# A change to a kernel

A Trainium2 kernel in raw Bass. Each change is traced through the code before it is run; then its result is given, and at the end why.

## The inputs

From the reference program:

~~~python
kernel_name = 'mk_macaron_d1_jaxref_r8_beb9ea'
_drawn_inputs = setup_inputs
def setup_inputs(seed: int=0):
    np.random.seed(seed)
    _w = jnp.asarray
    def _L0_attn_setup():
        import jax, jax.numpy as jnp
        import numpy as np
        D_MODEL = 128
        N_HEAD = 16
        HEAD_DIM = D_MODEL // N_HEAD
        EPS = 1e-06
        B, T = (4, 128)
        def _eml(x, agg, eps=EPS):
            return jnp.log(jnp.abs(x) + eps) - jnp.log(agg + eps)
        def _split_heads(t):
            b, s, _ = t.shape
            return t.reshape(b, s, N_HEAD, HEAD_DIM).transpose(0, 2, 1, 3)
        key = jax.random.key(seed)
        k0, k1, k2, k3 = jax.random.split(key, 4)
        x = jax.random.normal(k0, (B, T, D_MODEL), dtype=jnp.float32)
        bound = 0.1 / np.sqrt(D_MODEL)
        w_qkv = jax.random.uniform(k1, (3 * D_MODEL, D_MODEL), jnp.float32, -bound, bound)
        w_ky = jax.random.uniform(k2, (D_MODEL, D_MODEL), jnp.float32, -bound, bound)
        w_proj = jax.random.uniform(k3, (D_MODEL, D_MODEL), jnp.float32, -bound, bound)
        return {'x': x, 'w_qkv': w_qkv, 'w_ky': w_ky, 'w_proj': w_proj}
    _L0_attn_in = _L0_attn_setup()
    def _L0_ffn_setup():
        import jax, jax.numpy as jnp
        import numpy as np
        S, N, D, F, E = (256, 8, 128, 512, 8)
        STD = 0.02
        key = jax.random.key(seed)
        ks = jax.random.split(key, 5)
        x = jax.random.normal(ks[0], (S, N, D), dtype=jnp.float32)
        Wg = jax.random.normal(ks[1], (E, D), dtype=jnp.float32) * STD
        W1 = jax.random.normal(ks[2], (E, F, D), dtype=jnp.float32) * STD
        b1 = jnp.zeros((E, F), dtype=jnp.float32)
        W2 = jax.random.normal(ks[3], (E, D, F), dtype=jnp.float32) * STD
        b2 = jnp.zeros((E, D), dtype=jnp.float32)
        return {'x': x, 'Wg': Wg, 'W1': W1, 'b1': b1, 'W2': W2, 'b2': b2}
    _L0_ffn_in = _L0_ffn_setup()
    _d = {'L0_attn_x': _L0_attn_in['x'], 'L0_attn_w_qkv': _L0_attn_in['w_qkv'], 'L0_attn_w_ky': _L0_attn_in['w_ky'], 'L0_attn_w_proj': _L0_attn_in['w_proj'], 'L0_ffn_Wg': _L0_ffn_in['Wg'], 'L0_ffn_W1': _L0_ffn_in['W1'], 'L0_ffn_b1': _L0_ffn_in['b1'], 'L0_ffn_W2': _L0_ffn_in['W2'], 'L0_ffn_b2': _L0_ffn_in['b2']}
    _x0 = _d['L0_attn_x']
    _d['L0_attn_x'] = jax.random.normal(jax.random.fold_in(jax.random.key(seed), 1), (4, 512, 128), dtype=_x0.dtype)
    del _x0
    return _d
def setup_inputs(seed=0):
    import zlib
    import numpy as np
    out = dict(_drawn_inputs(seed))
    spreads = {'L0_ffn_b1': (0.0, 0.8), 'L0_ffn_b2': (0.0, 0.457)}
    factors = {'L0_attn_w_qkv': 8.0,
     'L0_attn_w_ky': 8.0,
     'L0_attn_w_proj': 8.0,
     'L0_ffn_Wg': 2.965,
     'L0_ffn_W1': 5.925,
     'L0_ffn_W2': 5.367}
    for name, (base, spread) in spreads.items():
        noise = np.random.default_rng([zlib.crc32(name.encode()), seed]).standard_normal(out[name].shape)
        drawn = base * np.exp(spread * noise) if base else spread * noise
        out[name] = jnp.asarray(drawn.astype(out[name].dtype))
    for name, factor in factors.items():
        out[name] = (out[name] * factor).astype(out[name].dtype)
    return out
~~~

## The kernel

This version passes the check below. Parts that the changes do not touch are left out, as marked.

~~~python
import numpy as np
import concourse.bass as bass
from concourse import mybir
from contextlib import ExitStack
P = 128
NT = 16
NB, TB = 4, 4
SEQ = TB * P
E, F = 8, 512
FC = F // P
W1_W = F + FC
RING = 4
FETCHED, FASTER = 4, 7
NS = NT + E - 1
H, HD = 16, 8
HP = H // 2
TERMS = 3
Q_TERMS = (0, 0, 1, 1, 0, 2, 1, 2)
K_TERMS = (0, 1, 0, 1, 2, 0, 2, 1)
PRODUCTS = len(Q_TERMS)
KROWS = HD * PRODUCTS
SQRT, EXP_AND_LN, GELU = 3, 6, 10
EPS = 1e-6
LN_EPS = 1e-5
SCALE = float(1.0 / np.sqrt(HD))
CLIP = 15.0 / SCALE
MASKED = -3.0e4
STEPS = NB * HP
LAG = HP + 4
SEG_J = ((0,), (3, 1), (2,))
SEG_N = (512, 512, 256)
SEG_MASK = (128, 0, 128)
Y_TILES = (((3, 0),), ((2, 0), (0, 384)), ((1, 0),))
Y_N = (512, 512, 256)
Y_MASK = (0, 128, 256)
Y_EXPS = (2, 6, 8)
QUAD = 32
PJ_BANK = 4
SLOTS = (slice(0, 2), slice(2, 4), slice(4, 6))
TWO_SLOTS = LAG
AV_BANK = 6
QV_BANK = 6
WEIGH_TILES = (0, 1, 3, 2)
AO_COL = 256
J_OFF = {0: 0, 3: 512, 1: 640, 2: 1024}
HEAD_W = 1280
STACK_DMAS = 16 * PRODUCTS
A_AT = HP - 1
R_AT = A_AT + 1
Q_AT = R_AT + 1
C_AT = LAG + HP - 1
V_AT = C_AT + 1
N_AT = LAG + HP + 1
T_AT = N_AT + 1
P_AT = T_AT + 1
X_AT = P_AT + 1
END_STEP = (NB - 1) * HP + X_AT + 2
LN_PARTS = ((0, 0, 2), (0, 2, 4), (1, 0, 1), (1, 1, 4), (2, 0, 3), (2, 3, 4))
PROJECTIONS = ((0, 0), (1, 0), (2, 0), (0, 1), (1, 1), (2, 1), (0, 2), (0, 3), (1, 2), (1, 3), (2, 2), (2, 3))
STACKS = ((0, 1), (1, 2), (2, 3), (3, 4), (4, 5), (5, 6), (6, 8), (8, 10), (10, 12))
FIRST_PROJECTIONS = 3
FIRST_ROWS = 2
LN_EARLY = (NB - 1) * HP + N_AT
TURN_AT = ((NB - 1) * HP + Q_AT + 8, (NB - 1) * HP + Q_AT + 9, STEPS + LAG - 1, (NB - 1) * HP + X_AT)
ROUTE_TILES = ((0, 8), (8, 16)), ((0, 8), (8, 16))
SCORE_BANKS, RANK_BANKS, INDEX_BANK, COEF_BANK = ((2, 3), (3, 2)), ((4, 5), (5, 4)), 2, 3
DVE_ROWS = 11
TURN_BANK = ((0, 1, 0, 1), (0, 1, 0, 7), (7, 7, 0, 1))
def part_no(r, i):
    return r * len(ROUTE_TILES[0]) + i + 1
def leaving(v):
    return v - 3 if v % 2 == 1 and 0 <= v - 3 < STEPS else None
def fills_before(s):
    return 3 * min(s, STEPS) + 3 * max(0, min(s - LAG, STEPS))
def a_fill(s, g):
    return fills_before(s) + (2 * g + 1 if s >= LAG else g)
def b_fill(v, g):
    return fills_before(v + LAG) + (2 * g if v + LAG < STEPS else g)
def slot(n):
    return n % 2 if n < 3 * TWO_SLOTS else (n + 2) % 3
def ao_fill(v):
    return b_fill(v, 2) if v < STEPS else fills_before(v + LAG)
HEADS_IN = {ao_fill(v): leaving(v) + 2 for v in range(STEPS + 3) if leaving(v) is not None}
def build(nc, x_in, wattn_in, wg_in, w1_in, w2_in, b2_in, out):
    f32, bf16, u32, i32 = mybir.dt.float32, mybir.dt.bfloat16, mybir.dt.uint32, mybir.dt.int32
    ALU, ACT, AX = mybir.AluOpType, mybir.ActivationFunctionType, mybir.AxisListType.X
    ds = bass.ds
    ctx = ExitStack()
    with ctx:
        def sb(name, shape, dt=f32):
            return ctx.enter_context(nc.sbuf_tensor(name, shape, dt))
        def sem(name):
            return ctx.enter_context(nc.semaphore(name))
        X = sb("X", [P, NT, P])
# ... lines 95 to 99 left out
        REM = R1[:, 4096:5120].rearrange("p (r n) -> p r n", r=2)
        WB = R1[:, 0:5120].rearrange("p (r n) -> p r n", r=2)
        QP3 = R1[:, 5120:5888].bitcast(bf16).rearrange("p (t n) -> p t n", t=TERMS)
        AOT = R1[:, 5888:6400]
        AO = R1[:, 6400:6976].rearrange("p (i h c) -> p i h c", i=TB, h=H)
        NUM = R1[:, 6976:7488].rearrange("p (i h c) -> p i h c", i=TB, h=H)
        OT = R1[:, 7488:8000]
        QREM = OT
# ... lines 108 to 112 left out
        VS = R2[:, HEAD_W:1536].rearrange("p (k h c) -> p k h c", k=2, h=H)
# ... lines 114 to 116 left out
        QS, YS, KS = stacks[:, 0], stacks[:, 1], stacks[:, 2]
        XSF = R3[:, 0:NT * 2 * P]
        XS = XSF.rearrange("p (t d) -> p t d", t=NT)
        XT = R3[:, 18048:18048 + NT * P]
        TC = R3[:, 20992:20992 + NT * TERMS * NS // 2].bitcast(bf16)\
# ... lines 122 to 124 left out
        RH = R3[:, 22528:23552].bitcast(bf16).rearrange("p (n r) -> p n r", n=NT)
        TH = R3[:, 23552:23552 + NT * NT // 2].bitcast(bf16).rearrange("p (n t) -> p n t", n=NT)
        TI = R3[:, 23680:23680 + NT * NT].bitcast(bf16).rearrange("p (n k t) -> p n k t", n=NT, k=2)
        SH = R3[:, 23936:23936 + NT * NS // 2].bitcast(bf16).rearrange("p (n s) -> p n s", n=NT)
        HT = R3[:, 8960:9984].rearrange("p (r n) -> p r n", r=2)
# ... lines 130 to 146 left out
        QT = sb("QT", [P, NT, P])
        VF = sb("V", [P, NT * H * (HD + 1) + QUAD])
        V = VF[:, 0:NT * H * (HD + 1)].rearrange("p (n h c) -> p n h c", n=NT, h=H)
        QPS = sb("QPS", [P, 2, HP, SEQ], bf16)
        QB = QPS[:, 0, :, :].rearrange("p q n -> p (q n)")[:, 0:TERMS * 2 * SEQ]\
            .rearrange("p (t n) -> p t n", t=TERMS)
        LATE = R1[:, 5888:7424].bitcast(bf16).rearrange("p (t n) -> p t n", t=TERMS)
        SP3 = (LATE, R2B[:, 0], R2B[:, 2], QB, LATE, R2B[:, 0])
        CL3 = sb("CL3", [P, 2, SEQ])
        CL = [CL3] + [R2[:, 1536 + a:1536 + a + 2 * n].rearrange("p (r n) -> p r n", r=2)
                      for a, n in ((0, 4 * P), (8 * P, 2 * P))]
        WA = sb("WA", [P, 5, P])
        WH = sb("WH", [P, 2, P])
        WG = sb("WG", [P, E])
        WC = sb("WC", [P, E])
# ... lines 162 to 165 left out
        MA = sb("MA", [P, SEQ + P])
        MB = sb("MB", [P, 5 * P], i32)
        utri = sb("utri", [P, P], bf16)
        onesb = sb("onesb", [P, P], bf16)
        em8 = sb("em8", [P, E])
        rows = sb("rows", [P, P], bf16)
# ... lines 172 to 184 left out
        PS = ctx.enter_context(nc.psum_tensor("PS", [P, 8, 512], f32))
        rows_d = nc.dram_tensor("rows_d", (NT * P, 2 * P), f32, kind="Internal").ap()
        x_d = nc.dram_tensor("x_d", (NT * P, P), f32, kind="Internal").ap()
# ... lines 188 to 224 left out
        s_dn = sem("down_done")
        s_tc = sem("tile_onehot_coefficients_ready")
        s_cf = sem("slot_coefficients_summed")
        s_y = sem("y_copied")
# ... lines 229 to 275 left out
        WCOL = (0, 2, 3)
        def weights(v):
            return (WB[:, 0].rearrange("p (r n) -> p r n", r=2), WB[:, 1].rearrange("p (r n) -> p r n", r=2),
                    R2W)[v % 3]
        def stack_rows(t):
            return slice(t, P, PRODUCTS)
        def spread(a, axis, n):
            shape = list(a.shape)
            shape[axis] = n
            return a.broadcast_to(shape)
        def ckf(b):
            return ck[:, b % 2, :, :].rearrange("p i h -> p (i h)")
        block = ctx.enter_context(nc.Block())
        def rows_of(terms, term):
            return [t for t in range(len(terms)) if terms[t] == term]
# ... lines 291 to 297 left out
            def load_w1(r, s, k):
                e = sp.value_load(emap[0:1, ds(s, 1)], min_val=0, max_val=E - 1)
                sp.wait_ge(s_h, s + (r * NS - RING + 1))
                sp.dma_start(W1[:, k, :], w1_in[ds(e, 1), :, :].rearrange("o p n -> p (o n)"))\
                    .then_inc(s_w1[k], 16)
            def slots(r):
                sp.wait_ge(s_pos, r + 1)
                with sp.Fori(0, NS // RING - 1) as g:
                    for k in range(RING):
                        load_w1(r, g * RING + (RING + k), k)
                done = (NS // RING - 1) * RING
                for k in range(NS % RING):
                    load_w1(r, done + RING + k, k)
            def store_x(b):
                sp.dma_start(rows_d[b * SEQ:(b + 1) * SEQ, P:2 * P].rearrange("(n p) d -> p n d", p=P),
                             X[:, b * TB:(b + 1) * TB, :]).then_inc(s_xnd, 16)
            def store_xn(k, b):
                sp.wait_ge(s_xn, NT * k + TB * (b + 1))
                sp.dma_start(rows_d[b * SEQ:(b + 1) * SEQ, 0:P].rearrange("(n p) d -> p n d", p=P),
                             XN1[:, b * TB:(b + 1) * TB, :]).then_inc(s_xnd, 16)
# ... lines 318 to 330 left out
            def stack(i, terms=(0, 1, 2)):
                m0, m1 = STACKS[i]
                which, b0 = PROJECTIONS[m0]
                dst = (QS, YS, KS)[which]
                for term in terms:
                    sp.wait_ge((s_hi, s_mid, s_lo)[term], m1)
                    for t in rows_of(K_TERMS if which else Q_TERMS, term):
                        sp.dma_start(dst[stack_rows(t), :, b0 * SEQ:(b0 + m1 - m0) * SEQ],
                                     SP3[m0 // 2][:, term, m0 % 2 * SEQ:(m0 % 2 + m1 - m0) * SEQ])\
                            .then_inc(s_stk[i], 16)
# ... lines 341 to 350 left out
            def half_stack(i, half, terms=(0, 1, 2)):
                dst = (QS, YS)[i]
                written = (s_stk0, s_stk)[half][i]
                for term in terms:
                    sp.wait_ge((s_hi, s_mid, s_lo)[term], i + 1)
                    for t in rows_of(K_TERMS if i else Q_TERMS, term):
                        sp.dma_start(dst[stack_rows(t), half * HP // 2:(half + 1) * HP // 2, 0:SEQ],
                                     SP3[0][half * P // 2:(half + 1) * P // 2, term, i * SEQ:(i + 1) * SEQ])\
                            .then_inc(written, 16)
# ... lines 360 to 387 left out
        def _(pool):
# ... lines 389 to 394 left out
            pool.iota(em8[:, :], [[1, E]], base=-E, channel_multiplier=0, **ok).then_inc(s_c0, 1)
            pool.memset(onesb[:, :], 1.0).then_inc(s_c0, 1)
            pool.memset(utri[:, :], 1.0).then_inc(s_c0, 1)
            pool.wait_ge(s_c0, 5)
# ... lines 399 to 429 left out
            def row_onehots(r):
                pool.wait_ge(s_row, r + 1)
                for n in range(DVE_ROWS, NT):
                    pool.tensor_scalar(RH[:, n, :], rows[:, :], rowno[:, n:n + 1], None,
                                       ALU.is_equal).then_inc(s_rh, 1)
            def scaled_differences(r):
                pool.wait_ge(s_nb, 2 * r + 2)
                pool.wait_ge(s_sh, part_no(r, 1))
                pool.tensor_tensor(ex, sh, spread(lnt[:, 2, :].rearrange("p (n o) -> p n o", o=1), 2, E),
                                   ALU.mult).then_inc(s_shr, 1)
# ... lines 440 to 453 left out
            def gather(r):
                pool.wait_ge(s_src, r + 1)
                pool.wait_ge(s_xnd, 2 * 16 * NB * (r + 1))
                for t in range(NT):
                    if t >= FETCHED:
                        fetch_in_slot(r, t)
                    pool.indirect_dma_start(XS[:, t, :], None, rows_d,
                                            bass.IndirectOffsetOnAxis(source[:, t:t + 1], 0))\
                        .then_inc(s_xl[t], 16)
            def scatter_back(r):
                for t in range(NT):
                    pool.wait_ge(s_y, r * NS + t + E)
                    to = bass.IndirectOffsetOnAxis(source[:, t:t + 1], 0)
                    if r == 0:
                        pool.indirect_dma_start(x_d, to, XS[:, t, P:2 * P], None).then_inc(s_xd, 16)
                    else:
                        pool.indirect_dma_start(out, to, XS[:, t, P:2 * P], None).then_inc(s_out, 16)
# ... lines 471 to 479 left out
            def term_of(m, term):
                return SP3[m // 2][:, term, m % 2 * SEQ:(m % 2 + 1) * SEQ]
            def second_term(m):
                pool.wait_ge(s_rem, m + 1)
                pool.tensor_copy(term_of(m, 1), REM[:, m % 2, :]).then_inc(s_mid, 1)
            def third_term(m):
                pool.wait_ge(s_mid, m + 1)
                pool.tensor_tensor(term_of(m, 2), REM[:, m % 2, :], term_of(m, 1), ALU.subtract).then_inc(s_lo, 1)
            done = [0]
            def link(ins):
                done[0] += 1
                ins.then_inc(s_pool, 1)
                pool.wait_ge(s_pool, done[0])
            def agg_sums(b):
                pool.wait_ge(s_e, 2 * TB * HP * (b + 1))
                a = agg[:, :, :, b * HP:(b + 1) * HP].rearrange("p i par s -> p (i par) s")
                by_pair = [rt[:, k, :].rearrange("p (i s) -> p i s", s=HP) for k in range(2)]
                link(pool.tensor_scalar(by_pair[0], a, 2.0, 5 * EPS, ALU.mult, ALU.add))
                pool.tensor_scalar(by_pair[1], a, 3 * EPS, None, ALU.add).then_inc(s_apre, 1)
            def scale_q(b):
                t4 = rt[:, 1, :]
                pool.wait_ge(s_arec, b + 1)
                link(pool.tensor_scalar(t4, t4, SCALE, None, ALU.mult))
                for i in range(TB):
                    q = QT[:, b * TB + i, :].rearrange("p (par d pair) -> p par d pair", par=2, d=HD)
                    r = spread(t4[:, i * H:(i + 1) * H].rearrange(
                        "p (par o pair) -> p par o pair", par=2, o=1), 2, HD)
                    pool.tensor_tensor(q, q, r, ALU.mult).then_inc(s_qsc, 1)
# ... lines 508 to 528 left out
            def key_counts(b):
                pool.wait_ge(s_ck, b + 1)
                if b:
                    pool.wait_ge(s_num, b)
                den = rt[:, 5, :]
                seen_h = spread(seen[:, :].rearrange("p (n o) -> p n o", o=1), 2, H)
                link(pool.tensor_tensor(den.rearrange("p (i h) -> p i h", i=TB), ck[:, b % 2, :, :],
                                        seen_h, ALU.mult))
                pool.tensor_scalar(den, den, EPS, None, ALU.add).then_inc(s_dpre, 1)
            def scaled_q_terms(b):
                pool.wait_ge(s_qrem, b + 1)
                if b:
                    pool.wait_ge(s_qps, STACK_DMAS * b)
                pool.tensor_copy(QP3[:, 1, :], QREM).then_inc(s_qmid, 1)
                pool.wait_ge(s_qmid, b + 1)
                pool.tensor_tensor(QP3[:, 2, :], QREM, QP3[:, 1, :], ALU.subtract).then_inc(s_qlo, 1)
# ... lines 545 to 597 left out
            def tables(number):
                act.add_instruction(mybir.InstLoadActFuncSet(
                    name=nc.get_next_instruction_name(), act_func_set_id=number,
                    engine=mybir.EngineType.Activation, ins=[], outs=[]))
            def deviations(part):
                _, b0, b1 = LN_PARTS[part]
                act.wait_ge(s_var, part + 1)
                act.activation(lnt[:, 1, b0 * TB:b1 * TB], lnt[:, 0, b0 * TB:b1 * TB], ACT.Sqrt)\
                    .then_inc(s_std, 1)
            def copy_xnt(k, b0, b1, xnt):
                for g in range(b0, b1):
                    act.wait_ge(s_tp, NB * k + g + 1)
                    act.activation(xnt[:, g * SEQ:(g + 1) * SEQ], PS[:, TURN_BANK[k][g], :], ACT.Copy)\
                        .then_inc(s_xnt, 1)
            def normal_rows(n0, n1, norms):
                act.wait_ge(s_nb, norms)
                for n in range(n0, n1):
                    act.activation(XN1[:, n, :], X[:, n, :], ACT.Identity, bias=shift[:, n:n + 1],
                                   scale=lnt[:, 2, n:n + 1]).then_inc(s_xn, 1)
            def gelu(r, s, k):
                act.wait_ge(s_up, s + (r * NS + 1))
                for c in range(FC):
                    if c == 0 and (not isinstance(s, int) or s >= 2):
                        act.wait_ge(s_dn, s + (r * NS - 1))
                    last = act.activation(HT[:, k % 2, c * P:(c + 1) * P],
                                          PS[:, k % 2, c * P:(c + 1) * P], ACT.Gelu,
                                          bias=W1[:, k, F + c:F + c + 1])
                last.then_inc(s_h, 1)
            def ffn(r):
                act.wait_ge(s_shr, r + 1)
                act.activation(ex, ex, ACT.Exp).then_inc(s_ex, 1)
                act.wait_ge(s_pos, r + 1)
                for k in range(RING):
                    e = act.value_load(emap[0:1, k:k + 1], min_val=0, max_val=E - 1)
                    act.dma_start(W1[:, k, :], w1_in[ds(e, 1), :, :].rearrange("o p n -> p (o n)"))\
                        .then_inc(s_w1[k], 16)
                tables(GELU)
                for k in range(RING):
                    gelu(r, k, k)
                with act.Fori(1, NS // RING) as g:
                    for k in range(RING):
                        gelu(r, g * RING + k, k)
                for s in range(NS // RING * RING, NS):
                    gelu(r, s, s % RING)
# ... lines 642 to 663 left out
            def second_term(m):
                u, c = m // 2, m % 2
                act.wait_ge(s_rem, m + 1)
                act.activation(SP3[u][:, 1, c * SEQ:(c + 1) * SEQ], REM[:, c, :], ACT.Copy)\
                    .then_inc(s_mid, 1)
            def q_rows(t):
                act.wait_ge(s_qv, t + 1)
                act.activation(QT[:, 2 * t:2 * t + 2, :],
                               PS[:, QV_BANK + t % 2, :]
                               .rearrange("p (n c) -> p n c", n=2)[:, :, 0:P],
                               ACT.Copy).then_inc(s_qc, 1)
            def first_keys(term, ready):
                act.wait_ge(ready, 2)
                for t in rows_of(K_TERMS, term):
                    act.dma_start(YS[stack_rows(t), 0:HP // 2, 0:SEQ], SP3[0][0:P // 2, term, SEQ:2 * SEQ])\
                        .then_inc(s_stk0[1], 16)
# ... lines 680 to 706 left out
            def exponentials(s, g):
                act.wait_ge(s_read, a_fill(s, g) + 1)
                for i, at in Y_TILES[g]:
                    for par in range(2):
                        e = CL[g][:, par, at:at + (i + 1) * P]
                        act.activation(e, e, ACT.Exp, scale=SCALE,
                                       accum_out=aggf[:, ds(s + (2 * i + par) * STEPS, 1)])\
                            .then_inc(s_e, 1)
            def logs(v, part):
                act.wait_ge(s_read, b_fill(v, (0, 2)[part]) + 1)
                w = weights(v)[:, :, (0, SEQ)[part]:(SEQ, HEAD_W)[part]]
                act.activation(w, w, ACT.Ln, bias=1.0, scale=1.0).then_inc(s_ln, 1)
            def av_out(v):
                act.wait_ge(s_av, TB * (v // 2 + 1))
                if v == 0:
                    act.wait_ge(s_stk[7], STACK_DMAS)
                else:
                    act.wait_ge(s_aotp, v // 2)
                act.activation(AOT, PS[:, AV_BANK, :], ACT.Copy).then_inc(s_aot, 1)
# ... lines 726 to 759 left out
        def _(dve):
            done = [0]
            def mark(ins, times=1):
                done[0] += times
                ins.then_inc(s_dve, 1)
            def settle():
                dve.wait_ge(s_dve, done[0])
            def link(ins):
                mark(ins)
                settle()
            def moments(b):
                for n in range(b * TB, (b + 1) * TB):
                    mark(dve.bn_stats(stats[:, n, :], X[:, n, :]))
                settle()
                for n in range(b * TB, (b + 1) * TB):
                    mark(dve.bn_aggr(mv[:, n, :], stats[:, n, :]))
            def variance(part):
                _, b0, b1 = LN_PARTS[part]
                settle()
                dve.tensor_scalar(lnt[:, 0, b0 * TB:b1 * TB], mv[:, b0 * TB:b1 * TB, 1], LN_EPS, None, ALU.add)\
                    .then_inc(s_var, 1)
# ... lines 781 to 792 left out
            def deviation(part):
                variance(part)
                inverse(part)
            def normal_rows(part, xn):
                _, b0, b1 = LN_PARTS[part]
                for n in range(b0 * TB, b1 * TB):
                    dve.tensor_scalar(xn[:, n, :], X[:, n, :], mv[:, n, 0:1], lnt[:, 2, n:n + 1],
                                      ALU.subtract, ALU.mult).then_inc(s_xn, 1)
            def layer_norm(part, xn):
                deviation(part)
                normal_rows(part, xn)
            def over_n(a, k=NT):
                return spread(a.rearrange("p (o e) -> p o e", o=1), 1, k)
            def over_e(a, k=E):
                return spread(a.rearrange("p (n o) -> p n o", o=1), 2, k)
            def centre():
                dve.wait_ge(s_ws, 1)
                dve.scalar_tensor_tensor(out=WC[:, :], in0=PS[:, 6, 0:E], scalar=-1.0 / P, in1=WG[:, :],
                                         op0=ALU.mult, op1=ALU.add).then_inc(s_wc, 1)
            def of_part(bank, n0, n1):
                return PS[:, bank, n0 * E:n1 * E].rearrange("p (n e) -> p n e", n=n1 - n0)
            def route_scores(r, i):
                n0, n1 = ROUTE_TILES[r][i]
# ... lines 816 to 831 left out
            def route_ranks(r, i):
                n0, n1 = ROUTE_TILES[r][i]
                n = n1 - n0
                oh_, posm_ = (a[:, n0:n1, :] for a in (oh, posm))
                dve.wait_ge(s_rk, part_no(r, i))
                link(dve.tensor_tensor(posm_, of_part(RANK_BANKS[r][i], n0, n1), oh_, ALU.mult))
                link(dve.reduce_sum(posf[:, n0:n1], posm_, axis=AX))
            def slot_map(r):
# ... lines 840 to 858 left out
                dve.wait_ge(s_ix, r + 1)
                dve.tensor_copy(source, PS[:, INDEX_BANK, 0:NT]).then_inc(s_src, 1)
                link(dve.scalar_tensor_tensor(out=slot_of, in0=cmin, scalar=float(E), in1=tile,
                                              op0=ALU.add, op1=ALU.add))
# ... lines 863 to 874 left out
            def copy_xt(r, t):
                dve.wait_ge(s_px, r * NT + t + 1)
                dve.tensor_copy(XT[:, t * P:(t + 1) * P], PS[:, 4 + t % 2, 0:P]).then_inc(s_vx, 1)
            def slot_coefficients(r):
                dve.wait_ge(s_cf, r + 1)
                link(dve.reduce_sum(scoef[:, :], PS[:, COEF_BANK, 0:TERMS * NS]
                                    .rearrange("p (k s) -> p s k", k=TERMS), axis=AX))
            def slot_rows(r, s):
                e = dve.value_load(emap[0:1, s:s + 1], min_val=max(0, s - NT + 1), max_val=min(E - 1, s))
                return e, XSF[:, ds(e * (-2 * P) + (2 * P * s + P), P)]
            def add_bias(r, s, e, x):
                if s < NT:
                    dve.wait_ge(s_xl[s], 16 * (r + 1))
                dve.wait_ge(s_y, r * NS + s)
                dve.scalar_tensor_tensor(out=x, in0=B2[:, ds(e * P, P)], scalar=scoef[:, s:s + 1], in1=x,
                                         op0=ALU.mult, op1=ALU.add).then_inc(s_xb, 1)
            def slot_out(r, s, x):
                dve.wait_ge(s_xb, r * NS + s + 1)
                dve.wait_ge(s_dn, s + (r * NS + 1))
                dve.scalar_tensor_tensor(out=x, in0=PS[:, s % 2 + 6, 0:P], scalar=scoef[:, s:s + 1], in1=x,
                                         op0=ALU.mult, op1=ALU.add).then_inc(s_y, 1)
            def constants():
                dve.wait_ge(s_c, 8)
                link(dve.tensor_scalar(MB[:, :], MB[:, :], 1, None, ALU.logical_shift_right))
            def ffn(r):
                slot_map(r)
                for t in range(2):
                    copy_xt(r, t)
                slot_coefficients(r)
                dve.wait_ge(s_b, 16 * (r + 1))
                e, x = slot_rows(r, 0)
                add_bias(r, 0, e, x)
                for s in range(NS):
                    if s + 2 < NT:
                        copy_xt(r, s + 2)
                    slot_out(r, s, x)
                    if s + 1 < NS:
                        e, x = slot_rows(r, s + 1)
                        add_bias(r, s + 1, e, x)
                if r == 0:
                    constants()
            def reloaded(b):
                dve.wait_ge(s_xg[b], 16)
                moments(b)
            def loaded(b):
                dve.wait_ge(s_x[b], 16)
                moments(b)
            centre()
            loaded(0)
            loaded(1)
            deviation(0)
            route_scores(0, 0)
            loaded(2)
            route_ranks(0, 0)
            loaded(3)
            route_scores(0, 1)
            deviation(1)
            route_ranks(0, 1)
            ffn(0)
            def remainder(m):
                u, c = m // 2, m % 2
                dve.wait_ge(s_hi, m + 1)
                if m >= 2:
                    dve.wait_ge(s_lo, m - 1)
                dve.tensor_tensor(REM[:, c, :], PS[:, PJ_BANK + c, :], SP3[u][:, 0, c * SEQ:(c + 1) * SEQ],
                                  ALU.subtract).then_inc(s_rem, 1)
            def v_rows(t):
                dve.wait_ge(s_qc, t + 1)
                for k in range(2):
                    dve.tensor_copy(V[:, 2 * t + k, :, 0:HD],
                                    PS[:, QV_BANK + t % 2, k * 2 * P + P:(k + 1) * 2 * P].rearrange(
                                        "p (h c) -> p h c", h=H)).then_inc(s_vc, 1)
            def last_term(m):
                u, c = m // 2, m % 2
                dve.wait_ge(s_mid, m + 1)
                dve.tensor_tensor(SP3[u][:, 2, c * SEQ:(c + 1) * SEQ], REM[:, c, :],
                                  SP3[u][:, 1, c * SEQ:(c + 1) * SEQ], ALU.subtract).then_inc(s_lo, 1)
            reloaded(0)
            layer_norm(2, XN2)
            for b in range(1, NB):
                reloaded(b)
            variance(3)
            remainder(0)
            inverse(3)
            remainder(1)
            for m in range(2):
                last_term(m)
            normal_rows(3, XN2)
            def clip_scores(s, g):
                n = Y_N[g]
                dve.wait_ge(s_pa, 6 * s + 2 * (g + 1))
                if s:
                    dve.wait_ge(s_e, 8 * (s - 1) + Y_EXPS[g])
                mask = MA[:, Y_MASK[g]:Y_MASK[g] + n].rearrange("p (o n) -> p o n", o=1)
                dve.scalar_tensor_tensor(
                    out=CL[g][:, :, :], in0=PS[:, SLOTS[slot(a_fill(s, g))], 0:n], scalar=-CLIP,
                    in1=spread(mask, 1, 2), op0=ALU.max, op1=ALU.min).then_inc(s_read, 1)
            def abs_scores(v, g):
                n, at = SEG_N[g], 512 * g
                dve.wait_ge(s_pb, 6 * v + 2 * (g + 1))
                if v == 2 and g == 0:
                    for i in (2, 3, 4, 5, 8):
                        dve.wait_ge(s_stk[i], STACK_DMAS)
                elif v >= 3:
                    dve.wait_ge(s_av, TB * ((v - 3) // 2) + (1, 3, 4)[g])
                mask = MB[:, SEG_MASK[g]:SEG_MASK[g] + n].rearrange("p (o n) -> p o n", o=1)
                dve.tensor_tensor(
                    weights(v)[:, :, at:at + n].bitcast(i32),
                    PS[:, SLOTS[slot(b_fill(v, g))], 0:n].bitcast(i32),
                    spread(mask, 1, 2), ALU.bitwise_and).then_inc(s_read, 1)
            def heads_out(v):
                dve.wait_ge(s_aotp, v // 2 + 1)
                w = 2 * (HD + 1)
                bank = 2 * slot(ao_fill(v + 3))
                for par in range(2):
                    at = v % HP * (HD + 1) + par * HP * (HD + 1)
                    dve.tensor_copy(
                        AO.rearrange("p i h c -> p i (h c)")[:, :, at:at + w],
                        PS[:, bank, AO_COL:AO_COL + TB * 2 * w].rearrange("p (i r) -> p i r", i=TB)
                        [:, :, par * w:(par + 1) * w]).then_inc(s_ao, 1)
            def v_prefix(b):
                dve.wait_ge(s_cv, b + 1)
                dve.wait_ge(s_ck, b + 1)
                if b:
                    dve.wait_ge(s_ot, b)
                dve.tensor_tensor(NUM.rearrange("p i h c -> p (i h) c"),
                                  PS[:, 7, :].rearrange("p (h c) -> p h c", c=HD),
                                  over_e(ckf(b), HD), ALU.mult).then_inc(s_vp, 1)
            def scaled_q_terms(b):
                dve.wait_ge(s_qt, b + 1)
                if b:
                    dve.wait_ge(s_qps, STACK_DMAS * b)
                dve.tensor_copy(QP3[:, 0, :], PS[:, 7, :]).then_inc(s_qhi, 1)
                dve.wait_ge(s_qhi, b + 1)
                dve.tensor_tensor(QREM, PS[:, 7, :], QP3[:, 0, :], ALU.subtract).then_inc(s_qrem, 1)
            def after(s):
                for b in range(NB):
                    at = s - b * HP
                    if at == R_AT:
                        dve.wait_ge(s_apre, b + 1)
                        dve.reciprocal(rt[:, 0:2, :], rt[:, 0:2, :]).then_inc(s_arec, 1)
                    if at == Q_AT:
                        scaled_q_terms(b)
                m = s - 1 + FIRST_PROJECTIONS
                if s == 1:
                    remainder(2)
                    dve.wait_ge(s_c, 9)
                    for t in range(FIRST_ROWS):
                        v_rows(t)
                if s and m < len(PROJECTIONS):
                    remainder(m)
                if FIRST_ROWS < s <= NT // 2:
                    v_rows(s - 1)
                for b in range(NB):
                    at = s - b * HP
                    if at == V_AT:
                        v_prefix(b)
                    if at == N_AT:
                        dve.wait_ge(s_dpre, b + 1)
                        dve.wait_ge(s_ao, HP * (b + 1))
                        den = rt[:, 5, :]
                        link(dve.tensor_tensor(den, den, AO.rearrange("p i h c -> p (i h) c")[:, :, HD],
                                               ALU.add))
                        dve.reciprocal(den, den).then_inc(s_drec, 1)
                        if b == NB - 1:
                            numf = NUM.rearrange("p i h c -> p (i h) c")
                            dve.wait_ge(s_sum, 1)
                            dve.wait_ge(s_drec, NB)
                            dve.tensor_tensor(numf, numf, over_e(den, HD), ALU.mult).then_inc(s_num, 1)
                    if at == X_AT:
                        dve.wait_ge(s_pr, b + 1)
                        xb = X[:, b * TB:(b + 1) * TB, :]
                        dve.tensor_tensor(xb, PS[:, 7, :].rearrange("p (n d) -> p n d", n=TB), xb,
                                          ALU.add).then_inc(s_xr, 1)
                        dve.wait_ge(s_xr, b + 1)
                        moments(b)
            for s in range(END_STEP):
                v = s - LAG
                if v == 1:
                    dve.wait_ge(s_lo, 12)
                for g in range(3):
                    if 0 <= v < STEPS:
                        abs_scores(v, g)
                    if g == 2 and leaving(v) is not None:
                        heads_out(leaving(v))
                    if s < STEPS:
                        clip_scores(s, g)
                after(s)
                if s == LN_EARLY - 1:
                    variance(4)
                if s == LN_EARLY:
                    route_scores(1, 0)
                    inverse(4)
                if s == LN_EARLY + 1:
                    route_ranks(1, 0)
            variance(5)
            inverse(5)
            route_scores(1, 1)
            route_ranks(1, 1)
            ffn(1)
        @block.tensor
        def _(pe):
            def turn(k, g):
                if k == 0:
                    pe.wait_ge(s_x[g], 16)
                if k == 2:
                    pe.wait_ge(s_xr, g + 1)
                if g >= 2 and k < 2:
                    pe.wait_ge(s_xnt, NB * k + g - 1)
                for j in range(TB):
                    n = g * TB + j
                    if k == 1:
                        pe.wait_ge(s_xn, NT + n + 1)
                    last = pe.transpose(PS[:, TURN_BANK[k][g], j * P:(j + 1) * P],
                                        (XN2 if k == 1 else X)[:, n, :], ident[:, :])
                last.then_inc(s_tp, 1)
            def gate(r, i, n0, n1):
                for n in range(n0, n1):
                    if n % TB == 0:
                        pe.wait_ge(s_xnt, 2 * NB * r + n // TB + 1)
                    last = pe.matmul(PS[:, SCORE_BANKS[r][i], n * E:(n + 1) * E], XNT1[:, n * P:(n + 1) * P],
                                     WC[:, :], start=True, stop=True)
                if n1 == ROUTE_TILES[r][i][1]:
                    last.then_inc(s_sc, 1)
            def ranks(r, i):
                n0, n1 = ROUTE_TILES[r][i]
                end = n1 + (n1 == NT)
                pe.wait_ge(s_oh, part_no(r, i))
                pe.matmul(PS[:, RANK_BANKS[r][i], n0 * E:end * E], utri[:, :], oh[:, n0:end, :],
                          start=True, stop=False)
                for n in range(end - 1):
                    first = max(n + 1, n0)
                    last = pe.matmul(PS[:, RANK_BANKS[r][i], first * E:end * E], onesb[:, :],
                                     spread(oh[:, n:n + 1, :], 1, end - first), start=False,
                                     stop=n == end - 2)
                last.then_inc(s_rk, 1)
            def idle_products(n):
                for _ in range(n):
                    pe.matmul(PS[:, 6, :], onesb[:, :],
                              spread(onesb[:, :].rearrange("p (o n) -> p o n", o=1), 1, TB),
                              start=True, stop=True)
            def slot_tokens(r):
                pe.wait_ge(s_ti, r + 1)
                for n in range(NT):
                    if n < DVE_ROWS:
                        pe.wait_ge(s_rhv, r * DVE_ROWS + n + 1)
                    else:
                        pe.wait_ge(s_rh, r * (NT - DVE_ROWS) + n - DVE_ROWS + 1)
                    for k in range(2):
                        last = pe.matmul(PS[:, INDEX_BANK, 0:NT], RH[:, n, :], TI[:, n, k, :],
                                         start=n == 0 and k == 0, stop=n == NT - 1 and k == 1)
                last.then_inc(s_ix, 1)
            def slot_coefficients(r):
                pe.wait_ge(s_tc, r + 1)
                for n in range(NT):
                    last = pe.matmul(PS[:, COEF_BANK, 0:TERMS * NS], RH[:, n, :], TC[:, n, :, :],
                                     start=n == 0, stop=n == NT - 1)
                last.then_inc(s_cf, 1)
            def sorted_transpose(r, t):
                pe.wait_ge(s_xl[t], 16 * (r + 1))
                if t >= 2:
                    pe.wait_ge(s_vx, r * NT + t - 1)
                pe.transpose(PS[:, 4 + t % 2, 0:P], XS[:, t, 0:P], ident[:, :]).then_inc(s_px, 1)
            def expert(s):
                return pe.value_load(emap[0:1, s:s + 1], min_val=max(0, s - NT + 1), max_val=min(E - 1, s))
            def up(r, s, e):
                if s < NT:
                    pe.wait_ge(s_vx, r * NT + s + 1)
                if s >= 2:
                    pe.wait_ge(s_h, r * NS + s - 1)
                pe.wait_ge(s_w1[s % RING], 16 * (r * ring_uses(s % RING) + s // RING + 1))
                for c in range(FC):
                    last = pe.matmul(PS[:, s % 2, c * P:(c + 1) * P],
                                     W1[:, s % RING, c * P:(c + 1) * P],
                                     XT[:, ds(e * (-P) + P * s, P)], start=True, stop=True)
                last.then_inc(s_up, 1)
            def down(r, s, e):
                pe.wait_ge(s_h, r * NS + s + 1)
                if s >= 2:
                    pe.wait_ge(s_y, r * NS + s - 1)
                for c in range(FC):
                    last = pe.matmul(PS[:, 6 + s % 2, 0:P], HT[:, s % 2, c * P:(c + 1) * P],
                                     W2[:, ds(e * F + c * P, P)], start=c == 0, stop=c == FC - 1)
                last.then_inc(s_dn, 1)
            def ring_uses(k):
                return len(range(k, NS, RING))
            def ffn(r):
                idle_products(12)
                slot_tokens(r)
                idle_products(14)
                pe.wait_ge(s_pos, r + 1)
                sorted_transpose(r, 0)
                e = None
                for s in range(NS + 1):
                    before = e
                    if s < NS:
                        e = expert(s)
                        up(r, s, e)
                    if s + 1 < NT:
                        sorted_transpose(r, s + 1)
                    if s == 0:
                        slot_coefficients(r)
                        pe.wait_ge(s_w2, 16 * (r + 1))
                    else:
                        down(r, s - 1, before)
            pe.wait_ge(s_c, 1)
            pe.wait_ge(s_wg, 16)
            pe.matmul(PS[:, 6, 0:E], ones[:, :], WG[:, :], start=True, stop=True).then_inc(s_ws, 1)
            turn(0, 0)
            turn(0, 1)
            pe.wait_ge(s_wc, 1)
            gate(0, 0, 0, 8)
            turn(0, 2)
            turn(0, 3)
            pe.wait_ge(s_c, 2)
            ranks(0, 0)
            gate(0, 1, 8, 16)
            ranks(0, 1)
            ffn(0)
            def project(m):
                which, b = PROJECTIONS[m]
                if m >= 2:
                    pe.wait_ge(s_hi, m - 1)
                    pe.wait_ge(s_rem, m - 1)
                if b == NB - 1:
                    pe.wait_ge(s_xnt, 2 * NB)
                pe.matmul(PS[:, PJ_BANK + m % 2, :], WH[:, m, :] if m < 2 else WA[:, WCOL[which], :],
                          XNT2[:, b * SEQ:(b + 1) * SEQ], start=True, stop=True).then_inc(s_pj, 1)
            def q_v_rows(t):
                if t >= 2:
                    pe.wait_ge(s_qc, t - 1)
                    pe.wait_ge(s_vc, 2 * (t - 1))
                if t == 3:
                    pe.wait_ge(s_xnt, 2 * NB)
                for k in range(2):
                    n = 2 * t + k
                    last = pe.matmul(PS[:, QV_BANK + t % 2, k * 2 * P:(k + 1) * 2 * P],
                                     XNT2[:, n * P:(n + 1) * P], WA[:, 0:2, :], start=True, stop=True)
                last.then_inc(s_qv, 1)
            pe.wait_ge(s_wa, 16)
            turn(1, 0)
            pe.wait_ge(s_xnt, NB + 1)
            pe.wait_ge(s_wh, 2)
            for m in range(2):
                project(m)
            for t in range(FIRST_ROWS):
                q_v_rows(t)
            project(2)
            for b in range(1, NB - 1):
                turn(1, b)
            pe.wait_ge(s_xnt, 2 * NB - 1)
            pe.wait_ge(s_c, 9)
            def slot_free(n):
                if n == 3 * TWO_SLOTS:
                    pe.wait_ge(s_hi, 12)
                    pe.wait_ge(s_rem, 12)
                elif n >= 2:
                    pe.wait_ge(s_read, n - (1 if n < 3 * TWO_SLOTS else 2))
                    if n - 3 in HEADS_IN:
                        pe.wait_ge(s_ao, HEADS_IN[n - 3])
            def scores_a(s, g):
                b, hp, n = s // HP, s % HP, a_fill(s, g)
                slot_free(n)
                for i, at in Y_TILES[g]:
                    for par in range(2):
                        rows = slice(64 * par, 64 * par + KROWS)
                        last = pe.matmul(PS[:, SLOTS[slot(n)], :][:, par, at:at + (i + 1) * P],
                                         QS[rows, hp, (b * TB + i) * P:(b * TB + i + 1) * P],
                                         YS[rows, hp, b * SEQ:b * SEQ + (i + 1) * P], start=True, stop=True)
                        if (i, at) == Y_TILES[g][-1]:
                            last.then_inc(s_pa, 1)
            def scores_b(v, g):
                b, hp, n = v // HP, v % HP, b_fill(v, g)
                slot_free(n)
                at = 0
                for j in SEG_J[g]:
                    w = SEQ - j * P
                    for par in range(2):
                        rows = slice(64 * par, 64 * par + KROWS)
                        last = pe.matmul(PS[:, SLOTS[slot(n)], :][:, par, at:at + w],
                                         KS[rows, hp, (b * TB + j) * P:(b * TB + j + 1) * P],
                                         QPS[rows, (b + 1) % 2, hp, j * P:SEQ], start=True, stop=True)
                        if j == SEG_J[g][-1]:
                            last.then_inc(s_pb, 1)
                    at += w
            def weigh(v, piece):
                j = WEIGH_TILES[piece]
                pe.wait_ge(s_ln, 2 * v + (3 if piece == 0 else 4))
                if piece == 0 and v:
                    pe.wait_ge(s_aot, v // 2)
                b = v // HP
                for u in (v, v + 1):
                    for par in range(2):
                        quad = QUAD * (2 * par + u % 2)
                        head = ((b * TB + j) * H + par * HP + u % HP) * (HD + 1)
                        last = pe.matmul(PS[quad:quad + QUAD, AV_BANK, j * P:SEQ],
                                         VF[:, head:head + QUAD],
                                         weights(u)[:, par, J_OFF[j]:J_OFF[j] + SEQ - j * P],
                                         start=piece == 0, stop=piece == TB - 1)
                last.then_inc(s_av, 1)
            def weighed_t(v):
                pe.wait_ge(s_aot, v // 2 + 1)
                slot_free(ao_fill(v + 3))
                used = ident[:, :].rearrange("p (q r) -> p q r", r=QUAD)[:, :, 0:HD + 1]
                for i in range(TB):
                    at = AO_COL + i * 4 * (HD + 1)
                    last = pe.matmul(PS[:, 2 * slot(ao_fill(v + 3)), at:at + 4 * (HD + 1)],
                                     AOT[:, i * P:(i + 1) * P], used, start=True, stop=True)
                last.then_inc(s_aotp, 1)
            def v_prefix(b, part):
                if part == 0:
                    if b + 1 < NB:
                        pe.wait_ge(s_qrem, b + 2)
                    if b:
                        pe.wait_ge(s_xr, b)
                    if b == NB - 1:
                        pe.wait_ge(s_xnt, 2 * NB + 2)
                    pe.matmul(PS[:, 7, :], tri[:, :], V[:, b * TB:(b + 1) * TB, :, 0:HD], start=True, stop=False)
                else:
                    pe.wait_ge(s_vs, b + 1)
                    pe.matmul(PS[:, 7, P:2 * P], ones[:, :], V[:, b * TB:b * TB + 1, :, 0:HD], start=False, stop=False)
                    pe.matmul(PS[:, 7, 2 * P:SEQ], ones[:, :], VS, start=False, stop=True).then_inc(s_cv, 1)
            def after(s):
                if s != 1 and s + FIRST_PROJECTIONS < len(PROJECTIONS):
                    project(s + FIRST_PROJECTIONS)
                if s == 2:
                    pe.wait_ge(s_qc, 2)
                    pe.wait_ge(s_vc, 4)
                    turn(1, NB - 1)
                if FIRST_ROWS <= s < NT // 2:
                    q_v_rows(s)
                if s == NT // 2 + 1:
                    pe.wait_ge(s_qc, NT // 2)
                    pe.wait_ge(s_vc, NT)
                for b in range(NB):
                    at = s - b * HP
                    if at == Q_AT:
                        pe.wait_ge(s_qsc, TB * (b + 1))
                        if b >= 2:
                            pe.wait_ge(s_xr, b - 1)
                        for i in range(TB):
                            last = pe.transpose(PS[:, 7, i * P:(i + 1) * P], QT[:, b * TB + i, :],
                                                ident[:, :])
                        last.then_inc(s_qt, 1)
                    if at == T_AT:
                        pe.wait_ge(s_num, b + 1)
                        for i in range(TB):
                            last = pe.transpose(PS[:, 7, i * P:(i + 1) * P],
                                                NUM[:, i, :, :].rearrange("p h c -> p (h c)"), ident[:, :])
                        last.then_inc(s_ot, 1)
                    if at == P_AT:
                        pe.wait_ge(s_otc, b + 1)
                        for i in range(TB):
                            last = pe.matmul(PS[:, 7, i * P:(i + 1) * P], OT[:, i * P:(i + 1) * P],
                                             WA[:, 4, :], start=True, stop=True)
                        last.then_inc(s_pr, 1)
            for s in range(END_STEP):
                v = s - LAG
                if s == 0:
                    for i in range(2):
                        pe.wait_ge(s_stk0[i], STACK_DMAS)
                if s == HP // 2:
                    for i in range(2):
                        pe.wait_ge(s_stk[i], STACK_DMAS)
                for i, (m0, _) in enumerate(STACKS):
                    which, b = PROJECTIONS[m0]
                    if i >= 2 and (v if which == 2 else s) == b * HP:
                        pe.wait_ge(s_stk[i], STACK_DMAS)
                if 0 <= v < STEPS and v % HP == 0:
                    pe.wait_ge(s_qps, STACK_DMAS * (v // HP + 1))
                for g in range(3):
                    if g == 2 and leaving(v) is not None:
                        weighed_t(leaving(v))
                    if 0 <= v < STEPS:
                        scores_b(v, g)
                    if g == 0 and leaving(v) is not None:
                        weigh(leaving(v), 2)
                        if s >= STEPS:
                            weigh(leaving(v), 3)
                    if g == 0 and s >= STEPS and leaving(v + 1) is not None:
                        weigh(leaving(v + 1), 0)
                    if s == 2 and g == 2:
                        project(1 + FIRST_PROJECTIONS)
                    if s < STEPS:
                        scores_a(s, g)
                    if s < STEPS and g == 0 and leaving(v) is not None:
                        weigh(leaving(v), 3)
                    if s < STEPS and g == 0 and leaving(v + 1) is not None:
                        weigh(leaving(v + 1), 0)
                    if g == (1 if s < STEPS else 2) and leaving(v + 1) is not None:
                        weigh(leaving(v + 1), 1)
                    if s % HP == C_AT % HP and 0 <= s - C_AT < STEPS:
                        for k in ((0,), (1,), ())[g]:
                            v_prefix((s - C_AT) // HP, k)
                after(s)
                if s == TURN_AT[0]:
                    pe.wait_ge(s_xr, NB - 1)
                    turn(2, 0)
                if s == TURN_AT[1]:
                    pe.wait_ge(s_xnt, 2 * NB + 1)
                    turn(2, 1)
                if s == TURN_AT[2]:
                    slot_free(fills_before(END_STEP) + 1)
                    turn(2, 2)
                if s == LN_EARLY - 1:
                    pe.wait_ge(s_read, fills_before(END_STEP))
                    gate(1, 0, 0, 2)
                if s == LN_EARLY:
                    gate(1, 0, 2, 8)
                if s == LN_EARLY + 1:
                    ranks(1, 0)
                    gate(1, 1, 8, 10)
                if s == LN_EARLY + 2:
                    gate(1, 1, 10, 12)
            pe.wait_ge(s_ao, STEPS)
            pe.wait_ge(s_aot, STEPS // 2)
            turn(2, 3)
            gate(1, 1, 12, 16)
            ranks(1, 1)
            ffn(1)
def kernel(L0_attn_x, L0_attn_w_qkv, L0_attn_w_ky, L0_attn_w_proj, L0_ffn_Wg, L0_ffn_W1, L0_ffn_b1,
           L0_ffn_W2, L0_ffn_b2):
    import concourse.bacc as bacc
    from concourse.bass_utils import run_bass_kernel_spmd
    def c(a):
        return np.ascontiguousarray(a)
    wq, wk, wv = np.split(np.asarray(L0_attn_w_qkv), 3, axis=0)
    def by_channel(w):
        return np.transpose(np.asarray(w).reshape(HP, 2, HD, P), (1, 2, 0, 3)).reshape(P, P).T
    def by_head(w):
        return np.transpose(np.asarray(w).reshape(HP, 2, HD, P), (1, 0, 2, 3)).reshape(P, P).T
    proj = np.transpose(np.asarray(L0_attn_w_proj).reshape(P, HP, 2, HD), (2, 1, 3, 0)).reshape(P, P)
    wattn = np.stack([by_channel(wq), by_head(wv), by_channel(L0_attn_w_ky), by_channel(wk), proj], 1)
    arrays = {
        "x": c(np.asarray(L0_attn_x).reshape(NT * P, P)),
        "wattn": c(wattn),
        "wg": c(np.asarray(L0_ffn_Wg).T),
        "w1": c(np.concatenate([np.transpose(np.asarray(L0_ffn_W1), (0, 2, 1)),
                                np.transpose(np.asarray(L0_ffn_b1).reshape(E, FC, P), (0, 2, 1))], 2)),
        "w2": c(np.transpose(np.asarray(L0_ffn_W2).reshape(E, P, FC, P), (3, 0, 2, 1)).reshape(P, E * F)),
        "b2": c(L0_ffn_b2),
    }
    nc = bacc.Bacc("TRN2", target_bir_lowering=False, num_devices=1)
    args = [nc.dram_tensor(n, a.shape, mybir.dt.from_np(a.dtype), kind="ExternalInput").ap()
            for n, a in arrays.items()]
    out = nc.dram_tensor("out", (NT * P, P), mybir.dt.float32, kind="ExternalOutput").ap()
# ... lines 1421 to 1424 left out
~~~

## The check

Each version is built for the chip and then run in the instruction-level simulator with its race detector on. The run must end, and the outputs must be finite and agree with the reference within bounds. A version can fail by a data race, a semaphore race, a deadlock, NaN or inf, wrong values, a read of memory that it has not written, or a refusal by the build. The simulator fills memory that was never written with NaN and refuses most reads of bytes that still belong to an earlier tile.

## Change 1, to the kernel above

~~~diff
--- before.py
+++ after.py
@@ -1108,9 +1108,9 @@
                                      spread(oh[:, n:n + 1, :], 1, end - first), start=False,
                                      stop=n == end - 2)
                 last.then_inc(s_rk, 1)
-            def idle_products(n):
+            def idle_products(n, bank=6):
                 for _ in range(n):
-                    pe.matmul(PS[:, 6, :], onesb[:, :],
+                    pe.matmul(PS[:, bank, :], onesb[:, :],
                               spread(onesb[:, :].rearrange("p (o n) -> p o n", o=1), 1, TB),
                               start=True, stop=True)
             def slot_tokens(r):
@@ -1161,7 +1161,7 @@
             def ffn(r):
                 idle_products(12)
                 slot_tokens(r)
-                idle_products(14)
+                idle_products((20, 14)[r])
                 pe.wait_ge(s_pos, r + 1)
                 sorted_transpose(r, 0)
                 e = None
@@ -1212,6 +1212,7 @@
                                      XNT2[:, n * P:(n + 1) * P], WA[:, 0:2, :], start=True, stop=True)
                 last.then_inc(s_qv, 1)
             pe.wait_ge(s_wa, 16)
+            idle_products(38, INDEX_BANK)
             turn(1, 0)
             pe.wait_ge(s_xnt, NB + 1)
             pe.wait_ge(s_wh, 2)
~~~

### Trace

1. The hunks.
   - Hunk 1: `idle_products(n, bank=6)` gains a bank argument, and its output becomes `PS[:, bank, :]`. Operands and flags stay the same, and it carries no semaphore.
   - Hunk 2: in `ffn(r)` the second burst becomes `(20, 14)[r]`, so 20 products for r=0 and 14 for r=1, in bank 6.
   - Hunk 3: `idle_products(38, INDEX_BANK)` is issued on PE after `pe.wait_ge(s_wa, 16)` and before `turn(1, 0)`, writing all of bank 2.

2. Legality. The stationary operand is `onesb[:, :]`, [128,128] bf16. The moving operand is a stride-0 spread to [128, 4, 128], which is 512 columns. The output is 512 fp32 = 2048 bytes, exactly one bank. `bank` is 6 or the module constant 2. `r` is a Python integer in `ffn(0)` and `ffn(1)`, so the tuple index gives 20, then 14. The new call comes after the definition of `idle_products`.

3. Who writes `onesb` before the new reads? Pool does, with `pool.memset(onesb[:, :], 1.0)`. PE executes `pe.wait_ge(s_c, 2)` and then uses `onesb` in `ranks(0, 0)`. The new reads come later on that queue. `onesb` is its own `sb` allocation, and no printed line rewrites it. The bf16 ones are also finite, so every idle product is 128.0.

4. The six extra products in `ffn(0)`. Could bank 6 still be read? Its earlier use is the `s_ws` matmul, read by `centre()`. PE waits `pe.wait_ge(s_wc, 1)` before `gate(0, 0, 0, 8)`, so that read is finished. The next consumer is `slot_out(0, 0, x)`, which waits `s_dn` ≥ 1, an increment made by `down(0, 0, e)`. By the Trainium skill's TensorE page, matmuls start and complete in program order, so all 20 idle products land before `down`. Its first chunk has `start=c == 0` and overwrites columns 0:128. Columns 128:512 hold 128.0, and `PS[:, s % 2 + 6, 0:P]` never reads them.

5. For r=1 the burst is still 14 in bank 6, so the call is unchanged. No reader is added there.

6. New bank 2 writes: is the route index still being read? `slot_tokens(0)` fills `PS[:, 2, 0:NT]`, and DVE executes `dve.tensor_copy(source, PS[:, INDEX_BANK, 0:NT]).then_inc(s_src, 1)`. Pool's gather waits `s_src` ≥ 1 and then increments each `s_xl[t]`. PE waits `s_xl[t]` ≥ 16 in `sorted_transpose(0, t)` for t=0..15, all before `ffn(0)` returns. That chain orders the copy before the first of the 38 products.

7. Do other readers of bank 2 remain? `SCORE_BANKS[0]` is (2, 3). The body of `route_scores` is partly left out, but `ranks(0, 0)` and `ranks(0, 1)` wait on `s_oh`, and `slot_tokens` rewrites the bank afterwards. Part of `slot_map` is left out too. DVE calls it before `copy_xt`, and PE waits `s_vx` ≥ 16 by slot 15. The last PE waits in `ffn(0)` are `s_h` ≥ 23 and `s_y` ≥ 21, from s=22 in `down`. GpSimd has no PSUM port. Some ACT lines are left out; the printed ACT reads nearby are `gelu` in banks 0 and 1, `copy_xnt` in banks 0, 1 and 7, and `q_rows` in banks 6 and 7.

8. Is there a bank conflict with the tail of the first FFN? While the 38 products run, DVE may still execute `slot_out(0, 21, x)` and `slot_out(0, 22, x)`. These read banks 7 and 6. The skill's PSUM page calls an overlap a collision only within one bank and quadrant, and bank 2 is neither of those. `COEF_BANK` 3 was consumed before the `s_y` increments that PE waits for.

9. What does the burst leave behind for attention? `turn(1, 0)` writes bank 0, `project(0)` and `project(1)` write banks 4 and 5, and `q_v_rows` uses banks 6 and 7. The first later user of bank 2 is `scores_a(0, 1)`: n=1, `slot(1)`=1, banks 2 and 3. Each of its tiles at 0, 128 and 384 is a `start=True` product to its own columns. The widths are 3·128 at 0 and 1·128 at 384, which cover all 512. Since these overwrite, the value 128.0 reaches no `clip_scores` read. That read waits `s_pa` ≥ 4, behind all the PE work.

   Correction to the tile list: `Y_TILES[1]` is `((2, 0), (0, 384))`, two tiles at 0 and 384. The full coverage stands.

10. Semaphores and progress. The burst neither waits nor increments, so no count shifts. PE is only later in reaching `turn(1, 0)`, whose waits on `s_xn` depend on DVE and ACT work already fed by `ffn(0)`. No producer for that work sits behind the burst, so no cycle forms.

11. Weighing. No fault was found. The riskiest new access is the first write to bank 2 after `ffn(0)`. It is closed by `pe.wait_ge(s_xl[t], 16 * (r + 1))` behind Pool's wait on `s_src`, and again by `pe.wait_ge(s_vx, r * NT + s + 1)`. A small doubt remains over the ACT lines left out. The forecast is that the version passes.

Verdict before the run: it passes the check (chance of passing: 95 in 100).

### Result

The version passed the check. It also gave the right result on a Trainium2 chip.

## Why change 1 passed

A near version failed with a data race:

~~~text
PsumBankConflict: PSUM bank conflict (core 0): DVE READ(PS) and the earlier PE WRITE(PS) both use PSUM bank 6, partitions 0-31, and nothing orders them: the earlier instruction is PE instruction #357 and engine DVE is only synchronized with PE instructions through #338.
Prior Instruction I-6120 :  PE Matmult out=[dt.float32@PS_set+3072:[[4096, 128], [1, 512]]] in=[dt.bfloat16@onesb_set:[[128, 128], [0, 4], [1, 128]], dt.bfloat16@onesb_set:[[128, 128], [1, 128]]] start_tensor_calc=True stop_tensor_calc=True tile_size=(128, 128) tile_position=(0, 0) 
[cut]
~~~

From that version to this one:

~~~diff
--- before.py
+++ after.py
@@ -1109,7 +1109,7 @@
                                      stop=n == end - 2)
                 last.then_inc(s_rk, 1)
-            def idle_products(n):
+            def idle_products(n, bank=6):
                 for _ in range(n):
-                    pe.matmul(PS[:, 6, :], onesb[:, :],
+                    pe.matmul(PS[:, bank, :], onesb[:, :],
                               spread(onesb[:, :].rearrange("p (o n) -> p o n", o=1), 1, TB),
                               start=True, stop=True)
@@ -1213,5 +1213,5 @@
                 last.then_inc(s_qv, 1)
             pe.wait_ge(s_wa, 16)
-            idle_products(38)
+            idle_products(38, INDEX_BANK)
             turn(1, 0)
             pe.wait_ge(s_xnt, NB + 1)
~~~

The easiest place to break is the 38-product burst placed straight after `ffn(0)`. PE's last `down(0, 22, ...)` waits only for `s_y` ≥ 21, so `slot_out(0, 21, x)` and `slot_out(0, 22, x)` may still read `PS[:, s % 2 + 6, 0:P]`, in banks 7 and 6. `pe.wait_ge(s_wa, 16)` says nothing about these two DVE reads.

The near version ran `idle_products(38)` in bank 6. Its message names a DVE read and a PE write in bank 6 that nothing orders; the write's 512 columns from bf16 `onesb` are the idle product. The read is likely that of `slot_out(0, 22, x)`. The rule comes from the message and the Trainium skill's PSUM page: two engines on one bank and quadrant need an order.

This version passes `INDEX_BANK`, bank 2, to `PS[:, bank, :]`. The index read there, `dve.tensor_copy(source, PS[:, INDEX_BANK, 0:NT])`, signals `s_src`. Pool's gather waits for it, and PE's `pe.wait_ge(s_xl[t], 16 * (r + 1))` waits for the gather. DVE's queue order also places that copy before the `s_vx` and `s_y` marks that PE waits for.

The next printed user of bank 2 is `scores_a(0, 1)`, a `start=True` write on the same queue that covers all 512 columns before `clip_scores` reads them.

The trace in hindsight. The forecast was right. Steps 6 and 8 decided it: step 6 orders the index copy before the burst, and step 8 names the two late reads in banks 7 and 6, the latter the likely near-version race. Step 9 is false at "tiles at 0, 128 and 384": `Y_TILES[1]` has two tiles, at 0 (384 columns) and 384 (128 columns). The step corrects this itself and its coverage stands. Step 7 leaned on partly unseen `route_scores` and `slot_map` and on ACT lines left out; the simulator pass settles its doubt about a further bank 2 access for this check. The chip's right result is a separate observation and proves no ordering.

To carry over. When filler matmuls are added after a pipelined loop on PE, compare the last wait of that loop with the last PSUM reads of the other engine. Choose a bank whose final read is already behind a PE wait and whose next use overwrites it.
